# A change to a kernel

A Trainium2 kernel in raw Bass. Each change is traced through the code before it is run; then its result is given, and at the end why.

## The inputs

From the reference program:

~~~python
kernel_name = 'mk_flamingo_gated_d4_seqx_r8_39d388'
~~~

The reference program's inputs, by name, type and shape:

~~~text
x: float32 [32, 64, 128]
ctx_768: float32 [32, 64, 96]
g_xattn: float32 [4]
g_ffn: float32 [4]
L0_xattn_Wq: float32 [128, 128]
L0_xattn_bq: float32 [128]
L0_xattn_Wk: float32 [96, 128]
L0_xattn_bk: float32 [128]
L0_xattn_Wv: float32 [96, 128]
L0_xattn_bv: float32 [128]
L0_ffn_w_gate: float32 [512, 128]
L0_ffn_w_up: float32 [512, 128]
L0_ffn_w_down: float32 [128, 512]
L1_xattn_ln1_g: float32 [128]
L1_xattn_ln1_b: float32 [128]
L1_xattn_ln2_g: float32 [96]
L1_xattn_ln2_b: float32 [96]
L1_xattn_Wq: float32 [128, 128]
L1_xattn_bq: float32 [128]
L1_xattn_Wk: float32 [96, 128]
L1_xattn_bk: float32 [128]
L1_xattn_Wv: float32 [96, 128]
L1_xattn_bv: float32 [128]
L1_xattn_Wo: float32 [128, 128]
L1_xattn_bo: float32 [128]
L1_ffn_gate_w: float32 [16, 128]
L1_ffn_w1: float32 [16, 128, 128]
L1_ffn_w2: float32 [16, 128, 128]
L1_ffn_shared_gu: float32 [256, 128]
L1_ffn_shared_down: float32 [128, 128]
L2_xattn_Wq: float32 [128, 128]
L2_xattn_Wk: float32 [96, 128]
L2_xattn_Wv: float32 [96, 128]
L2_xattn_Wo: float32 [128, 128]
L2_xattn_bo: float32 [128]
L2_ffn_w_gate: float32 [128, 8]
L2_ffn_w1: float32 [8, 128, 256]
L2_ffn_w3: float32 [8, 128, 256]
L2_ffn_w2: float32 [8, 256, 128]
L3_xattn_w_q: float32 [128, 128]
L3_xattn_b_q: float32 [128]
L3_xattn_w_k: float32 [96, 128]
L3_xattn_b_k: float32 [128]
L3_xattn_w_v: float32 [96, 128]
L3_xattn_b_v: float32 [128]
L3_xattn_w_o: float32 [128, 128]
L3_xattn_b_o: float32 [128]
L3_ffn_Wg: float32 [8, 128]
L3_ffn_W1: float32 [8, 352, 128]
L3_ffn_W2: float32 [8, 352, 128]
L3_ffn_W3: float32 [8, 128, 352]
~~~

## The kernel

This version passes the check below. Parts that the changes do not touch are left out, as marked.

~~~python
from contextlib import ExitStack
import numpy as np
import concourse.bass as bass
from concourse import mybir
F32 = mybir.dt.float32
BF16 = mybir.dt.bfloat16
U32 = mybir.dt.uint32
I32 = mybir.dt.int32
ALU = mybir.AluOpType
ACT = mybir.ActivationFunctionType
AX = mybir.AxisListType
P = 128
SEQS, LEN, DIM = 32, 64, 128
CTX = 96
TILES = SEQS * LEN // P
GROUPS = TILES // 4
EPS = 1e-5
HEADS, HEAD = 16, 8
INNER = 512
ROUND = 1.5 * 2.0 ** 23
FAR = -1.0e30
ATT_DEPTH = 8
QFF_DEPTH = 6
C_IDENT, C_HEAD, C_VALUE, C_SEQ, C_IOTA, C_END = 0, 128, 132, 260, 388, 404
# ... lines 25 to 33 left out
class Tile:
    def __init__(self, pair, r, least_pair):
        self.t = pair * 2 + r
        self.par = r % 2
        self.half = pair + r // 2
        self.least = least_pair * 2 + r
def tile_steps(eng, body, depth):
    def steps(pair, least, ends):
        for r in range(2):
            def at(d, r=r):
                tile = Tile(pair, r - d, least)
                if ends and not 0 <= tile.t < TILES:
                    return None
                return tile
            body(at)
    first = (depth + 3) // 2
    for pair in range(first):
        steps(pair, pair, True)
    with eng.Fori(first, TILES // 2) as pair:
        steps(pair, first, False)
    for pair in range(TILES // 2, (TILES + depth + 1) // 2):
        steps(pair, pair, True)
def build(nc, a, out, stop_after=8):
    with ExitStack() as ctx:
        def sb(name, shape, dt=F32):
            return ctx.enter_context(nc.sbuf_tensor(name, shape, dt))
        def sem(name):
            return ctx.enter_context(nc.semaphore(name))
# ... lines 62 to 75 left out
        key_bias4 = sb("key_bias4", [P, 4, 4])
        ctx_nat = sb("ctx_nat", [P, 2, P])
        ctx_norm = sb("ctx_norm", [P, 2, P])
        ctx_all = sb("ctx_all", [P, TILES, CTX])
        xn_all = sb("xn_all", [P, TILES, P])
        stats = sb("stats", [P, 2, TILES, 6])
# ... lines 82 to 101 left out
        on = sb("on", [P, 2, P])
# ... lines 103 to 126 left out
        v1 = xT
        gate_nat = sb("gate_nat", [16, 2, P])
        gate_w = sb("gate_w", [P, 3, 16])
        logit = sb("logit", [P, TILES, 16])
        cent = sb("cent", [P, TILES, 16])
        ex = sb("ex", [P, TILES, 16])
        rmax = sb("rmax", [P, TILES])
        rz = sb("rz", [P, TILES])
        rzi = sb("rzi", [P, TILES])
        best = sb("best", [P, TILES, 8])
        besti = sb("besti", [P, TILES, 8], U32)
        bestf = sb("bestf", [P, TILES, 8])
        wk = sb("wk", [P, TILES, 4])
        hit = sb("hit", [P, TILES, 16])
        hitw = sb("hitw", [P, TILES, 16])
        ew = sb("ew", [P, TILES, 17])
        w_nat = sb("w_nat", [P, 2, 3, 384])
        w_up = sb("w_up", [P, 2, 2, 384])
        w_dn = sb("w_dn", [P, 2, 3, P])
        sg = sb("sg", [P, 2, 512])
        h = sb("h", [P, 2, 3, 512])
        ps = ctx.enter_context(nc.psum_tensor("ps", [P, 8, 512], F32))
        p_score = ps[:, 0:4, 0:256]
        p_oT = ps[:, 4, 0:P]
        p_o = ps[:, 5, 0:288].rearrange("p (m b c) -> p m b c", m=8, b=2)
        p_in = ps[:, 6, 0:256]
        p_qk = ps[:, 6, 0:256]
        p_v = ps[:, 7, 0:256]
        p_y = ps[:, 7, 0:P]
        setup_loaded, later_loaded = sem("setup_loaded"), sem("later_loaded")
        x_loaded, ctx_all_loaded, q_loaded = sem("x_loaded"), sem("ctx_all_loaded"), sem("q_loaded")
        setup_const = sem("setup_const")
        setup_zero = sem("setup_zero")
        setup_pad = sem("setup_pad")
        setup_done, later_done = sem("setup_done"), sem("later_done")
        gates_done = sem("gates_done")
        ctx_loaded = [sem("ctx_loaded0"), sem("ctx_loaded1")]
        ln_link = sem("ln_link")
        xn_ready = sem("xn_ready")
        xnn_ready = sem("xnn_ready")
        row_done, row_copied, x_biased = sem("row_done"), sem("row_copied"), sem("x_biased")
        x_stats, ctx_stats, moe_stats = sem("x_stats"), sem("ctx_stats"), sem("moe_stats")
        in_turned, in_copied = sem("in_turned"), sem("in_copied")
        qk_projected, v_projected = sem("qk_projected"), sem("v_projected")
        qk_copied, v_copied = sem("qk_copied"), sem("v_copied")
        scored, top_ready, centered, exped = sem("scored"), sem("top_ready"), sem("centered"), sem("exped")
        p_turned, p_copied_act, p_copied_dve = sem("p_turned"), sem("p_copied_act"), sem("p_copied_dve")
        attended, sum_inverted, normed = sem("attended"), sem("sum_inverted"), sem("normed")
        o_turned, o_copied, y_done = sem("o_turned"), sem("o_copied"), sem("y_done")
        x_done = sem("x_done")
        qw_step, qw_rounded, qw_turned, qw_copied = sem("qw_step"), sem("qw_rounded"), sem("qw_turned"), sem("qw_copied")
        q_gu_ready, hs_top, hs_floor, q_stats = sem("q_gu_ready"), sem("hs_top"), sem("hs_floor"), sem("q_stats")
        q_down = sem("q_down")
        xq_ready, xq_turned, xq_copied = sem("xq_ready"), sem("xq_turned"), sem("xq_copied")
        gu_ready, silu_done, hid_ready = sem("gu_ready"), sem("silu_done"), sem("hid_ready")
        hs_ready, hq_scaled, hq_ready = sem("hs_ready"), sem("hq_scaled"), sem("hq_ready")
        hq_turned, hq_copied = sem("hq_turned"), sem("hq_copied")
        moe_xn, x_turned, x_copied = sem("moe_xn"), sem("x_turned"), sem("x_copied")
        gate_turned, gate_copied = sem("gate_turned"), sem("gate_copied")
        logits_done, logits_copied = sem("logits_done"), sem("logits_copied")
        route_link, route_asked, route_exp = sem("route_link"), sem("route_asked"), sem("route_exp")
        w_loaded = [sem("w_loaded0"), sem("w_loaded1")]
        w_turned, w_copied = sem("w_turned"), sem("w_copied")
        units_up, units_silu, units_h = sem("units_up"), sem("units_silu"), sem("units_h")
        moe_y, moe_used = sem("moe_y"), sem("moe_used")
        stored = sem("stored")
        x_d = a["x"].rearrange("(t b) s d -> t (b s) d", b=2)
        ctx_d = a["ctx_768"].rearrange("(t b) s d -> t (b s) d", b=2)
        out_d = out.rearrange("(t b) s d -> (b s) t d", b=2)
        class Moe:
            def __init__(self, layer, experts, shared, pieces, turned):
                self.layer, self.experts, self.shared = layer, experts, shared
                self.pieces, self.turned = pieces, turned
                self.passes = experts + shared
                self.units = 4 * len(pieces)
        MOES = {1: Moe(1, 16, 1, [(0, 128)], True),
                2: Moe(2, 8, 0, [(0, 128), (128, 128)], False),
                3: Moe(3, 8, 0, [(0, 128), (128, 128), (256, 96)], True)}
        base_units, base_passes, base_turned, base_loads = {}, {}, {}, {}
        u = p_ = tn = 0
        for L, m in MOES.items():
            base_units[L], base_passes[L], base_turned[L] = u, p_, tn
            u += m.units * m.passes
            p_ += m.passes
            tn += m.passes if m.turned else 0
        LOADS = {1: 2, 2: 3, 3: 7}
        def loads_of(L, n):
            return 3 if L == 1 and n == 0 else LOADS[L]
        for par in range(2):
            c = 0
            for L, m in MOES.items():
                base_loads[L, par] = c
                c += sum(loads_of(L, n) for n in range(par, m.passes, 2))
        def loads_until(L, n, half):
            extra = 1 if L == 1 and n.par == 0 else 0
            return (half + 1) * LOADS[L] + base_loads[L, n.par] + extra
        def x_ready(eng, sub, tile=None):
            if sub == 0:
                return
            L = (sub - 1) // 2
            if sub % 2 == 0 and L >= 1:
                eng.wait_ge(moe_used, 4 * (base_passes[L] + MOES[L].passes))
            else:
                base = {1: 0, 2: 16, 3: 32, 5: 48, 7: 64}[sub]
                eng.wait_ge(x_done, base + (TILES if tile is None else tile.t + 1))
        xn_base = {0: 0, 4: 16, 6: 32}
        x_done_base = {0: 0, 1: 16, 2: 32, 4: 48, 6: 64}
        class Att:
            def __init__(self, L):
                self.L, self.sub, self.base = L, 2 * L, 16 * L
                self.multi = L >= 2
                self.mbase = 16 * (L - 2)
                self.obase = 16 * (L - 1)
                self.scale = [1.0, P ** -0.5, HEAD ** -0.5, HEAD ** -0.5][L]
                self.p_oT, self.p_y, self.p_qk = (p_oT, p_y, p_qk) if self.multi else (ps[:, 1, 0:P], ps[:, 2, 0:P], ps[:, 3, 0:256])
        ATT = [Att(L) for L in range(4)]
        def free_again(eng, s, base, tile, lag, per=1):
            if base + per * (tile.least - lag + 1) > 0:
                eng.wait_ge(s, base + per * (tile.t - lag + 1))
        def att_sync(sp, A, later=None):
            if later:
                later()
            def body(at):
                if (i := at(0)) is not None:
                    free_again(sp, in_turned, A.base, i, 2)
                    sp.dma_start(ctx_nat[:, i.par, 0:CTX], ctx_d[i.t]).then_inc(ctx_loaded[i.par], 16)
            if A.L != 1:
                tile_steps(sp, body, 0)
        def att_vector(dve, A):
            x_ready(dve, A.sub)
            if A.L == 0:
                qff_scales(dve)
                dve.wait_ge(ctx_all_loaded, 16)
            else:
                if A.L == 1:
                    dve.wait_ge(q_stats, TILES)
                else:
                    dve.wait_ge(moe_stats, 4 * (A.L - 1))
                norm_roots(dve, 0)
            dve.wait_ge(row_done, A.L + 1)
            dve.tensor_scalar(bias_row[:, :], ps[:, 7, 0:P], gates[:, A.L:A.L + 1], None, ALU.mult).then_inc(row_copied, 1)
            dve.wait_ge(row_copied, A.L + 1)
            if A.L == 1:
                second = moments[:, 2, :, 1]
                linked_ln(dve, dve.tensor_tensor(second, moments[:, 0, :, 1], rstd[:, 0, :], ALU.mult))
                linked_ln(dve, dve.tensor_tensor(second, second, rstd[:, 0, :], ALU.mult))
                norm_roots(dve, 2)
                linked_ln(dve, dve.tensor_tensor(rstd[:, 2, :], rstd[:, 2, :], rstd[:, 0, :], ALU.mult))
            def body(at):
                if A.multi and (i := at(5)) is not None:
                    dve.wait_ge(p_turned, A.base + i.t + 1)
                    free_again(dve, attended, A.base, i, 2)
                    dve.tensor_copy(probT[:, i.par, 4:8, :], ps[:, 5, :].rearrange("p (m q) -> p m q", q=P)).then_inc(p_copied_dve, 1)
                if A.L >= 1 and (i := at(7)) is not None:
                    dve.wait_ge(y_done, A.obase + i.t + 1)
                    dve.wait_ge(x_biased, A.base + i.t + 1)
                    dve.scalar_tensor_tensor(x[:, i.t, :], A.p_y, gates[:, A.L:A.L + 1], x[:, i.t, :],
                                             ALU.mult, ALU.add).then_inc(x_done, 1)
                if (i := at(0)) is not None:
                    free_again(dve, in_turned, A.base, i, 2)
                    if A.L != 1:
                        norm_tile(dve, A.sub, i)
                    else:
                        r = i.par
                        dve.tensor_scalar(xnn[:, r, :], x[:, i.t, :], moments[:, 0, i.t, 0:1], rstd[:, 2, bass.ds(i.t, 1)],
                                          ALU.subtract, ALU.mult)
                        dve.tensor_scalar(ctx_norm[:, r, 0:CTX], ctx_all[:, i.t, :], moments[:, 1, i.t, 0:1],
                                          rstd[:, 1, bass.ds(i.t, 1)], ALU.subtract, ALU.mult).then_inc(xnn_ready, 1)
                if (i := at(4)) is not None:
# ... lines 296 to 348 left out
                if (i := at(2)) is not None:
                    dve.wait_ge(in_turned, A.base + i.t + 1)
                    dve.tensor_tensor(x[:, i.t, :], x[:, i.t, :], bias_row[:, :], ALU.add).then_inc(x_biased, 1)
                if A.L == 0 and (i := at(0)) is not None:
                    dve.bn_stats(stats[:, 1, i.t, :], ctx_all[:, i.t, :]).then_inc(ctx_stats, 1)
                if (i := at(8)) is not None:
                    dve.wait_ge(x_done, x_done_base[A.sub] + i.t + 1)
                    tile_stats(dve, i, A.base)
            tile_steps(dve, body, ATT_DEPTH)
        ln_links = [0]
        def linked_ln(dve, ins):
# ... lines 360 to 362 left out
        def tile_stats(dve, i, base):
            dve.bn_stats(stats[:, 0, i.t, :], x[:, i.t, :]).then_inc(x_stats, 1)
# ... lines 365 to 368 left out
        def norm_roots(dve, first, last=None):
# ... lines 370 to 377 left out
            some = slice(first, last + 1)
            root, var, half, guess = rstd[:, some, :], nr_a[:, some, :], nr_t[:, some, :], nr_i[:, some, :]
            linked(dve.tensor_scalar(var, moments[:, some, :, 1], EPS, None, ALU.add))
            linked(dve.tensor_scalar(guess, var.bitcast(I32), 1, None, ALU.arith_shift_right))
            linked(dve.tensor_scalar(root.bitcast(I32), guess, -1.0, float(0x5F3759DF), ALU.mult, ALU.add))
            for _ in range(3):
                linked(dve.tensor_tensor(half, var, root, ALU.mult))
                linked(dve.scalar_tensor_tensor(half, half, -0.5, root, ALU.mult, ALU.mult))
                linked(dve.scalar_tensor_tensor(root, half, 1.5, root, ALU.add, ALU.mult))
        def norm_tile(dve, sub, i):
            dve.tensor_scalar(xn[:, i.par, :], x[:, i.t, :], moments[:, 0, i.t, 0:1], rstd[:, 0, bass.ds(i.t, 1)],
                              ALU.subtract, ALU.mult).then_inc(xn_ready, 1)
        def att_scalar(act, A):
            def body(at):
                if (i := at(5)) is not None:
                    act.wait_ge(p_turned, A.base + i.t + 1)
                    free_again(act, attended, A.base, i, 2)
                    if A.multi:
                        act.copy(probT[:, i.par, 0:4, :], ps[:, 4, :].rearrange("p (m q) -> p m q", q=P)).then_inc(p_copied_act, 1)
                    else:
                        act.copy(probT[:, i.par, 0, :], ps[:, 4, 0:P]).then_inc(p_copied_act, 1)
                if (i := at(1)) is not None:
                    r = i.par
                    act.wait_ge(in_turned, A.base + i.t + 1)
                    free_again(act, v_projected, A.base, i, 2)
                    if A.L == 1:
                        act.activation(inT[:, r, 0, :], p_in[:, 0:P], ACT.Identity, bias=ln_col[:, 1:2], scale=ln_col[:, 0:1])
                        act.activation(inT[:, r, 1, :], p_in[:, P:2 * P], ACT.Identity, bias=ln_col[:, 3:4],
                                       scale=ln_col[:, 2:3]).then_inc(in_copied, 1)
                    elif A.multi:
                        act.copy(inT[:, r, 0, :], p_in[:, 0:P])
                        act.copy(ctx2[:, r, :, :, :], p_in[:, P:2 * P].rearrange("p (b k) -> p b k", b=2).unsqueeze(2)
                                 .broadcast_to([P, 2, 2, LEN])).then_inc(in_copied, 1)
                    else:
                        act.copy(inT[:, r, :, :], p_in.rearrange("p (a q) -> p a q", a=2)).then_inc(in_copied, 1)
                if A.L >= 1 and (i := at(6)) is not None:
                    act.wait_ge(o_turned, A.obase + i.t + 1)
                    free_again(act, y_done, A.obase, i, 2)
                    act.copy(oT[:, i.par, :], A.p_oT).then_inc(o_copied, 1)
                if (i := at(4)) is not None:
                    r = i.par
                    act.wait_ge(centered, A.base + i.t + 1)
                    if A.multi:
                        act.activation(prob[:, r, :], prob[:, r, :], ACT.Exp, scale=A.scale).then_inc(exped, 1)
                    else:
                        free_again(act, sum_inverted, A.base, i, 2)
                        act.activation(prob[:, r, 0:P], prob[:, r, 0:P], ACT.Exp, bias=top[:, r, 0:1],
                                       accum_out=rsum[:, r, 0:1]).then_inc(exped, 1)
                if (i := at(2)) is not None:
                    r = i.par
                    act.wait_ge(qk_projected, A.base + i.t + 1)
                    free_again(act, scored, A.base, i, 2)
                    if not A.multi:
                        act.activation(qT[:, r, :], A.p_qk[:, 0:P], ACT.Identity, bias=att_col[:, A.L, 0:1])
                    if A.multi:
                        for g in range(4):
                            rows = slice(32 * g, 32 * g + 32)
                            act.activation(qz[rows, r, g, :], A.p_qk[rows, 0:P], ACT.Identity, bias=att_col[rows, A.L, 0:1])
                        for n in range(4):
                            last = act.activation(kx[:, r, :, n, :], A.p_qk[:, P:2 * P].rearrange("p (b k) -> p b k", b=2),
                                                  ACT.Identity, bias=key_bias4[:, A.L, n:n + 1], scale=head_mask[:, n:n + 1])
                        last.then_inc(qk_copied, 1)
                    else:
                        act.activation(kT[:, r, :], A.p_qk[:, P:2 * P], ACT.Identity, bias=att_col[:, A.L, 1:2]).then_inc(qk_copied, 1)
            tile_steps(act, body, ATT_DEPTH)
        def att_tensor(pe, A):
            wq, wk_, wv, wo = (att_w[:, A.L, n, :] for n in range(4))
            def body(at):
                if (i := at(5)) is not None:
                    r = i.par
                    pe.wait_ge(exped, A.base + i.t + 1)
                    free_again(pe, p_copied_act, A.base, i, 1)
                    if A.multi:
                        free_again(pe, o_copied, A.obase, i, 2)
                        free_again(pe, normed, A.base, i, 1)
                        for m in range(8):
                            last = pe.transpose(ps[:, 4 + m // 4, P * (m % 4):P * (m % 4) + P], prob[:, r, P * m:P * m + P], ident)
                    else:
                        last = pe.transpose(ps[:, 4, 0:P], prob[:, r, 0:P], ident)
                    last.then_inc(p_turned, 1)
                if A.L >= 1 and (i := at(7)) is not None:
                    pe.wait_ge(o_copied, A.obase + i.t + 1)
                    if A.multi:
                        v = at(3)
                        pe.wait_ge(v_copied, A.base + (v.t + 1 if v is not None else TILES))
                    free_again(pe, x_done, x_done_base[A.sub], i, 1)
                    pe.matmul(A.p_y, oT[:, i.par, :], wo, start=True, stop=True).then_inc(y_done, 1)
                if (i := at(1)) is not None:
                    r = i.par
                    if A.L == 1:
                        pe.wait_ge(xnn_ready, i.t + 1)
                    else:
                        pe.wait_ge(xn_ready, xn_base[A.sub] + i.t + 1)
                        pe.wait_ge(ctx_loaded[r], 16 * (8 * (A.L - (A.L > 1)) + i.half + 1))
                    if A.multi:
                        free_again(pe, qk_copied, A.base, i, 2)
                    free_again(pe, in_copied, A.base, i, 1)
                    pe.transpose(p_in[:, 0:P], (xnn if A.L == 1 else xn)[:, r, :], ident)
                    pe.transpose(p_in[:, P:2 * P], (ctx_norm if A.L == 1 else ctx_nat)[:, r, :], ident).then_inc(in_turned, 1)
                if A.L >= 1 and (i := at(6)) is not None:
                    pe.wait_ge(normed, A.base + i.t + 1)
                    if A.multi:
                        p = at(5)
                        pe.wait_ge(p_copied_act, A.base + (p.t + 1 if p is not None else TILES))
                    free_again(pe, o_copied, A.obase, i, 1)
                    pe.transpose(A.p_oT, on[:, i.par, :], ident).then_inc(o_turned, 1)
                def project(i):
                    r = i.par
                    n = at(1) if A.multi else i
                    pe.wait_ge(in_copied, A.base + (n.t + 1 if n is not None else TILES))
                    free_again(pe, qk_copied, A.base, i, 1)
                    pe.matmul(A.p_qk[:, 0:P], wq, inT[:, r, 0, :], start=True, stop=True)
                    keys = ctx2[:, r, :, 0, :] if A.multi else inT[:, r, 1, :]
                    pe.matmul(A.p_qk[:, P:2 * P], wk_, keys, start=True, stop=True).then_inc(qk_projected, 1)
                if not A.multi and (i := at(2)) is not None:
                    project(i)
                if (i := at(5)) is not None:
                    r = i.par
                    pe.wait_ge(p_copied_act, A.base + i.t + 1)
                    pe.wait_ge(v_copied, A.base + i.t + 1)
                    if A.multi:
                        pe.wait_ge(p_copied_dve, A.mbase + i.t + 1)
                        for m in range(8):
                            last = pe.matmul(p_o[:, m, :, :], probT[:, r, m, :], vx[:, i.t, :, m, :], start=True, stop=True)
                    else:
                        free_again(pe, x_done if A.L == 0 else normed, A.base, i, 1)
                        last = pe.matmul(ps[:, 5, 0:P], probT[:, r, 0, :], v1[:, i.t, :], start=True, stop=True)
                    last.then_inc(attended, 1)
                if A.multi and (i := at(2)) is not None:
                    project(i)
                if (i := at(2)) is not None:
# ... lines 509 to 536 left out
            pe.wait_ge(row_copied, A.L + 1)
            tile_steps(pe, body, ATT_DEPTH)
        Q_G, Q_U, Q_T, Q_Y = (0, 1), (2, 3), 4, 6
        p16 = ps[:, 4:6, :].rearrange("p b n -> p (b n)").bitcast(BF16)
        p_xq = p16[:, 0:P]
        p_hq = p16[:, 1024:1024 + 512]
        def qff_scales(dve):
# ... lines 544 to 553 left out
            linked(dve.tensor_scalar(q_mean[:, 6:7], q_mean[:, 2:3], gates[:, 4:5], None, ALU.mult))
        def qff_round_weights(pool):
            link = [0]
            def linked(ins):
                link[0] += 1
                ins.then_inc(qw_rounded, 1)
                pool.wait_ge(qw_rounded, link[0])
            pool.wait_ge(qw_step, 3)
            for n in range(3):
                linked(pool.tensor_scalar(q_tmp[:, n, :], q_nat[:, n, :], q_scale[:, n:n + 1], 1.0, ALU.mult, ALU.min))
                linked(pool.tensor_scalar(q_tmp[:, n, :], q_tmp[:, n, :], -1.0, ROUND, ALU.max, ALU.add))
                linked(pool.tensor_scalar(q_int[:, n, :], q_tmp[:, n, :], -ROUND, None, ALU.add))
        def qff_vector(dve):
            dve.wait_ge(x_stats, TILES)
# ... lines 568 to 584 left out
            dve.wait_ge(q_gu_ready, 1)
            def body(at):
                if (i := at(5)) is not None:
                    dve.wait_ge(q_down, i.t + 1)
                    dve.wait_ge(hs_ready, 2 * i.t + 2)
                    dve.scalar_tensor_tensor(x[:, i.t, :], ps[:, Q_Y + i.par, 0:P], hs_down[:, bass.ds(i.t, 1)], x[:, i.t, :],
                                             ALU.mult, ALU.add).then_inc(x_done, 1)
                if (i := at(3)) is not None:
                    r = i.par
                    dve.wait_ge(hq_scaled, i.t + 1)
                    free_again(dve, hq_turned, 0, i, 2)
                    dve.tensor_scalar(hq[:, r, :], hq_t[:, r, :], -ROUND, None, ALU.add).then_inc(hq_ready, 1)
                if (i := at(1)) is not None:
                    r = i.par
                    dve.wait_ge(silu_done, i.t + 1)
                    free_again(dve, hq_scaled, 0, i, 2)
                    dve.scalar_tensor_tensor(hid[:, r, :], ps[:, Q_U[r], :], q_gu[:, i.t, 1:2], sil[:, r, :],
                                             ALU.mult, ALU.mult).then_inc(hid_ready, 1)
                if (i := at(1)) is not None:
                    r = i.par
                    dve.wait_ge(hid_ready, i.t + 1)
                    dve.tensor_reduce(hs_col[:, r, 0:1], hid[:, r, :], AX.X, ALU.max, apply_absolute_value=True).then_inc(hs_top, 1)
                if (i := at(6)) is not None:
                    dve.wait_ge(x_done, 16 + i.t + 1)
                    dve.bn_stats(stats[:, 0, i.t, :], x[:, i.t, :]).then_inc(q_stats, 1)
                if (i := at(1)) is not None:
                    r = i.par
                    dve.wait_ge(hs_top, i.t + 1)
                    dve.tensor_scalar(hs_col[:, r, 1:2], hs_col[:, r, 0:1], EPS, 1.0 / 127.0, ALU.max, ALU.mult).then_inc(hs_floor, 1)
                if (i := at(1)) is not None:
                    r = i.par
                    dve.wait_ge(hs_floor, i.t + 1)
                    dve.reciprocal(hs_inv[:, r:r + 1], hs_col[:, r, 1:2]).then_inc(hs_ready, 1)
                    dve.tensor_scalar(hs_down[:, bass.ds(i.t, 1)], hs_col[:, r, 1:2], q_mean[:, 6:7], None, ALU.mult).then_inc(hs_ready, 1)
            tile_steps(dve, body, QFF_DEPTH)
        def qff_turn_weights(act):
            for n in range(3):
                act.wait_ge(qw_turned, n + 2)
                act.copy(qw[:, n, :], p16[:, 1024 * (n % 2):1024 * (n % 2) + 512]).then_inc(qw_copied, 1)
        def qff_scalar(act):
            for g in range(4):
                act.wait_ge(xq_turned, g + 1)
                act.copy(xqT[:, 4 * g:4 * g + 4, :], p16[:, 1024 * (g % 2):1024 * (g % 2) + 512].rearrange("p (t q) -> p t q", q=P)).then_inc(xq_copied, 1)
            act.wait_ge(q_gu_ready, 1)
            def body(at):
                if (i := at(2)) is not None:
                    r = i.par
                    act.wait_ge(hs_ready, 2 * i.t + 2)
                    free_again(act, hq_ready, 0, i, 2)
                    act.activation(hq_t[:, r, :], hid[:, r, :], ACT.Identity, bias=round_col[:, 0:1], scale=hs_inv[:, r:r + 1]).then_inc(hq_scaled, 1)
                if (i := at(0)) is not None:
                    r = i.par
                    act.wait_ge(gu_ready, i.t + 1)
                    free_again(act, hid_ready, 0, i, 2)
                    act.activation(sil[:, r, :], ps[:, Q_G[r], :], ACT.Silu, scale=q_gu[:, i.t, 0:1]).then_inc(silu_done, 1)
                if (i := at(3)) is not None:
                    act.wait_ge(hq_turned, i.t + 1)
                    free_again(act, q_down, 0, i, 2)
                    act.copy(hqT[:, i.par, :, :], p_hq.rearrange("p (c q) -> p c q", q=P)).then_inc(hq_copied, 1)
            tile_steps(act, body, QFF_DEPTH)
        round_col = sb("round_col", [P, 1])
        def qff_sum_tensor(pe):
            pe.wait_ge(qw_step, 1)
            pe.matmul(ps[:, 3, 0:4], ones[:, :], q_sum[:, 0:4], start=True, stop=True).then_inc(qw_turned, 1)
        def qff_prepare_tensor(pe):
            for n in range(3):
                pe.wait_ge(qw_rounded, 3 * n + 3)
                if n == 2:
                    pe.wait_ge(qw_copied, 1)
                for c in range(4):
                    src = q_int[:, n, P * c:P * c + P]
                    last = pe.transpose(p16[:, 1024 * (n % 2) + P * c:1024 * (n % 2) + P * c + P], src, ident16[:, :])
                last.then_inc(qw_turned, 1)
        def qff_tensor(pe):
            x_ready(pe, 1)
            pe.wait_ge(qw_copied, 3)
            for g in range(4):
                pe.wait_ge(xq_ready, g + 1)
                if g >= 2:
                    pe.wait_ge(xq_copied, g - 1)
                for j in range(4):
                    last = pe.transpose(p16[:, 1024 * (g % 2) + P * j:1024 * (g % 2) + P * j + P], xq[:, 4 * g + j, :], ident16[:, :])
                last.then_inc(xq_turned, 1)
            pe.wait_ge(xq_copied, 4)
            def body(at):
                if (i := at(0)) is not None:
                    r = i.par
                    free_again(pe, hid_ready, 0, i, 2)
                    pe.matmul(ps[:, Q_G[r], :], xqT[:, i.t, :], qw[:, 0, :], start=True, stop=True)
                    pe.matmul(ps[:, Q_U[r], :], xqT[:, i.t, :], qw[:, 1, :], start=True, stop=True).then_inc(gu_ready, 1)
                if (i := at(4)) is not None:
                    r = i.par
                    pe.wait_ge(hq_copied, i.t + 1)
                    free_again(pe, x_done, 16, i, 2)
                    for c in range(4):
                        last = pe.matmul(ps[:, Q_Y + r, 0:P], hqT[:, r, c, :], qw[:, 2, P * c:P * c + P], start=(c == 0), stop=(c == 3))
                    last.then_inc(q_down, 1)
                if (i := at(3)) is not None:
                    pe.wait_ge(hq_ready, i.t + 1)
                    free_again(pe, hq_copied, 0, i, 1)
                    for c in range(4):
                        last = pe.transpose(p_hq[:, P * c:P * c + P], hq[:, i.par, P * c:P * c + P], ident16[:, :])
                    last.then_inc(hq_turned, 1)
            tile_steps(pe, body, QFF_DEPTH)
        BANK_T, BANK_G, BANK_U, BANK_Y = 0, (2, 3), (4, 5), (6, 7)
        class Pass:
            def __init__(self, n, par, half, least):
                self.n, self.par, self.half, self.least = n, par, half, least
            def next(self):
                return Pass(self.n + 1, 1 - self.par, self.half + self.par, self.least + 1)
        def expert_passes(eng, M, body):
            def fixed(n):
                body(Pass(n, n % 2, n // 2, n), n + 1 < M.passes)
            fixed(0)
            fixed(1)
            ends = (M.passes - 1) // 2
            with eng.Fori(1, ends) as pair:
                for r in range(2):
                    body(Pass(pair * 2 + r, r, pair, 2 + r), True)
            for n in range(2 * ends, M.passes):
                fixed(n)
        def weights_sync(sp, M, n, more=True):
            L, r = M.layer, n.par
            if L == 2:
                wait_free(sp, moe_y, 4 * base_passes[L], 4, n)
                for k, name in enumerate(("L2_ffn_w1", "L2_ffn_w3")):
                    sp.dma_start(w_up[:, r, k, 0:256], a[name][n.n]).then_inc(w_loaded[r], 16)
                sp.dma_start(w_dn[:, r, 0:2, :], a["L2_ffn_w2"][n.n].rearrange("(c p) d -> p c d", p=P)).then_inc(w_loaded[r], 16)
                return
            if L == 3 and n.least >= 2:
                wait_free(sp, w_turned2, 0, 1, n)
            else:
                wait_free(sp, w_turned, base_turned[L], 1, n)
            if L == 1:
                if isinstance(n.n, int) and n.n == 0:
                    gu = a["L1_ffn_shared_gu"]
                    sp.dma_start(w_nat[:, r, 0, 0:P], gu[0:P, :]).then_inc(w_loaded[r], 16)
                    sp.dma_start(w_nat[:, r, 1, 0:P], gu[P:2 * P, :]).then_inc(w_loaded[r], 16)
                    sp.dma_start(w_nat[:, r, 2, 0:P], a["L1_ffn_shared_down"]).then_inc(w_loaded[r], 16)
                else:
                    sp.dma_start(w_nat[:, r, 0, 0:P], a["L1_ffn_w1"][n.n - 1]).then_inc(w_loaded[r], 16)
                    sp.dma_start(w_nat[:, r, 2, 0:P], a["L1_ffn_w2"][n.n - 1]).then_inc(w_loaded[r], 16)
                return
            for k, name in enumerate(("L3_ffn_W1", "L3_ffn_W2")):
                for c, (off, size) in enumerate(M.pieces):
                    sp.dma_start(w_nat[0:size, r, k, P * c:P * c + P], a[name][n.n, off:off + size, :]).then_inc(w_loaded[r], 16)
            sp.dma_start(w_nat[:, r, 2, 0:352], a["L3_ffn_W3"][n.n]).then_inc(w_loaded[r], 16)
        def wait_free(eng, s, base, per, n, lag=2):
            if base + per * (n.least - lag + 1) > 0:
                eng.wait_ge(s, base + per * (n.n - lag + 1))
        def moe_sync(sp, M):
            L = M.layer
            if L == 2:
                sp.wait_ge(moe_y, 4 * base_passes[2])
                sp.wait_ge(w_copied, base_turned[2])
            expert_passes(sp, M, lambda n, more: weights_sync(sp, M, n))
        def turn_weights(pe, M, n):
            L, r = M.layer, n.par
            if not M.turned:
                return
            pe.wait_ge(w_loaded[r], 16 * loads_until(L, n, n.half))
            wait_free(pe, w_copied, base_turned[L], 1, n, 1)
            shared = L == 1 and isinstance(n.n, int) and n.n == 0
            if L == 3:
                for k in range(2):
                    for c, (off, size) in enumerate(M.pieces):
                        pe.transpose(ps[:, BANK_T + k, off:off + size], w_nat[0:size, r, k, P * c:P * c + P], ident[0:size, 0:size])
                last = pe.transpose(ps[:, BANK_T, 352:480], w_nat[:, r, 2, 0:P], ident)
                last = pe.transpose(ps[:, BANK_T + 1, 352:480], w_nat[:, r, 2, P:2 * P], ident)
                last.then_inc(w_turned, 1)
            else:
                last = pe.transpose(ps[:, BANK_T, 0:P], w_nat[:, r, 0, 0:P], ident)
                if shared:
                    last = pe.transpose(ps[:, BANK_T, P:2 * P], w_nat[:, r, 1, 0:P], ident)
                last = pe.transpose(ps[:, BANK_T + 1, 0:P], w_nat[:, r, 2, 0:P], ident)
                last.then_inc(w_turned, 1)
        def moe_tensor(pe, M):
            L, nc_ = M.layer, len(M.pieces)
            ub, yb, sub = base_units[L], 4 * base_passes[L], 2 * L + 1
            x_ready(pe, sub)
            if L != 2:
                k = 0 if L == 1 else 1
                pe.transpose(ps[:, 7, 0:16], gate_nat[:, k, :], ident[0:16, 0:16]).then_inc(gate_turned, 1)
                pe.wait_ge(gate_copied, k + 1)
            for g in range(4):
                pe.wait_ge(moe_xn, 4 * (L - 1) + g + 1)
                if g >= 2:
                    pe.wait_ge(x_copied, 4 * (L - 1) + g - 1)
                for j in range(4):
                    last = pe.transpose(ps[:, BANK_G[g % 2], P * j:P * j + P], xn_all[:, 4 * g + j, :], ident)
                last.then_inc(x_turned, 1)
            for g in range(4):
                pe.wait_ge(x_copied, 4 * (L - 1) + g + 1)
                for t in range(4 * g, 4 * g + 4):
                    last = pe.matmul(ps[:, BANK_Y[1], 16 * t:16 * t + 16], xT[:, t, :], gate_w[:, L - 1, :], start=True, stop=True)
            last.then_inc(logits_done, 1)
            turn_weights(pe, M, Pass(0, 0, 0, 0))
            def body(n, more):
                r = n.par
                if M.turned:
                    pe.wait_ge(w_copied, base_turned[L] + n.n + 1)
                else:
                    pe.wait_ge(w_loaded[r], 16 * loads_until(L, n, n.half))
                up = L != 1 or (isinstance(n.n, int) and n.n == 0)
                def down(g):
                    pe.wait_ge(units_h, ub + M.units * n.n + nc_ * (g + 1))
                    if g == 1 and isinstance(n.n, int) and n.n == 0:
                        pe.wait_ge(logits_copied, L)
                    wait_free_group(pe, moe_used, yb, n, g, 2)
                    for j in range(4):
                        for c, (off, size) in enumerate(M.pieces):
                            last = pe.matmul(ps[:, BANK_Y[g % 2], P * j:P * j + P], h[0:size, g % 2, c, P * j:P * j + P],
                                             w_dn[0:size, r, c, :], start=(c == 0), stop=(c == nc_ - 1))
                    last.then_inc(moe_y, 1)
                for g in range(4):
                    for c, (off, size) in enumerate(M.pieces):
                        k = g * nc_ + c
                        if ub + M.units * n.least + k - 1 > ub:
                            pe.wait_ge(units_h, ub + M.units * n.n + k - 1)
                        s = k % 2
                        rhs = xT[:, 4 * g:4 * g + 4, :].rearrange("p t q -> p (t q)")
                        last = pe.matmul(ps[0:size, BANK_G[s], :], w_up[:, r, 0, off:off + size], rhs, start=True, stop=True)
                        if up:
                            last = pe.matmul(ps[0:size, BANK_U[s], :], w_up[:, r, 1, off:off + size], rhs, start=True, stop=True)
                        last.then_inc(units_up, 1)
                    if g:
                        down(g - 1)
                if more:
                    turn_weights(pe, M, n.next())
                down(3)
            expert_passes(pe, M, body)
        def wait_free_group(eng, s, base, n, g, lag):
            if base + 4 * n.least + g - lag + 1 > 0:
                eng.wait_ge(s, base + 4 * n.n + g - lag + 1)
        def moe_scalar(act, M):
            L, nc_ = M.layer, len(M.pieces)
            ub, yb = base_units[L], 4 * base_passes[L]
            if L != 2:
                k = 0 if L == 1 else 1
# ... lines 824 to 831 left out
            if L < 3:
# ... lines 833 to 835 left out
                else:
                    act.activation(rz[:, :], rmax[:, :], ACT.Tanh, scale=0.5).then_inc(route_exp, 1)
            def body(n, more):
                r = n.par
                up = L != 1 or (isinstance(n.n, int) and n.n == 0)
                for g in range(4):
                    for c, (off, size) in enumerate(M.pieces):
                        k = g * nc_ + c
                        act.wait_ge(units_up, ub + M.units * n.n + k + 1)
                        if up:
                            if ub + M.units * n.least + k - 1 > 0:
                                act.wait_ge(units_h, ub + M.units * n.n + k - 1)
                            act.activation(sg[0:size, k % 2, :], ps[0:size, BANK_G[k % 2], :], ACT.Silu).then_inc(units_silu, 1)
                        else:
                            wait_free_group(act, moe_y, yb, n, g, 2)
                            act.activation(h[0:size, g % 2, c, :], ps[0:size, BANK_G[k % 2], :], ACT.Silu).then_inc(units_h, 1)
                if more:
                    copy_weights(act, M, n.next())
            expert_passes(act, M, body)
        def copy_weights(act, M, n):
            L, r = M.layer, n.par
            if not M.turned:
                return
            act.wait_ge(w_turned, base_turned[L] + n.n + 1)
            wait_free(act, moe_y, 4 * base_passes[L], 4, n)
            if L == 3:
                act.copy(w_up[:, r, 0, 0:352], ps[:, BANK_T, 0:352])
# ... lines 863 to 875 left out
        def turn_weights(pe, M, n):
            plain_turn(pe, M, n)
            if M.layer == 3:
                pe.wait_ge(w_part, n.n + 1)
                pe.transpose(ps[0:96, BANK_T, 0:P], w_nat[:, n.par, 2, 256:352], ident).then_inc(w_turned2, 1)
        def moe_vector(dve, M):
            L, nc_ = M.layer, len(M.pieces)
            ub, yb, sub = base_units[L], 4 * base_passes[L], 2 * L + 1
            K, E = {1: 4, 2: 2, 3: 2}[L], M.experts
            dve.wait_ge(x_stats, 16 * (L + 1))
# ... lines 886 to 938 left out
            link_base[L + 1] = link[0]
            def body(n, more):
                up = L != 1 or (isinstance(n.n, int) and n.n == 0)
                def add(g):
                    dve.wait_ge(moe_y, yb + 4 * n.n + g + 1)
                    wait_free(dve, moe_used, yb + g, 4, n, 1) if n.least else None
                    for j in range(4):
                        t = 4 * g + j
                        last = dve.scalar_tensor_tensor(x[:, t, :], ps[:, BANK_Y[g % 2], P * j:P * j + P], ew[:, t, bass.ds(n.n, 1)],
                                                        x[:, t, :], ALU.mult, ALU.add)
                    last.then_inc(moe_used, 1)
                    if not more and L < 3:
                        dve.wait_ge(moe_used, yb + 4 * n.n + g + 1)
                        for t in range(4 * g, 4 * g + 4):
                            last = dve.bn_stats(stats[:, 0, t, :], x[:, t, :])
                        last.then_inc(moe_stats, 1)
                for g in range(4):
                    for c, (off, size) in enumerate(M.pieces):
                        k = g * nc_ + c
                        if up:
                            dve.wait_ge(units_silu, sb_[L] + M.units * n.n + k + 1)
                            wait_free_group(dve, moe_y, yb, n, g, 2)
                            dve.tensor_tensor(h[0:size, g % 2, c, :], sg[0:size, k % 2, :], ps[0:size, BANK_U[k % 2], :],
                                              ALU.mult).then_inc(units_h, 1)
                    if g:
                        add(g - 1)
                add(3)
            expert_passes(dve, M, body)
        link_base = {1: 0}
        sb_ = {1: 0, 2: 4, 3: 4 + 8 * 8}
        NAMES = {0: ("L0_xattn_Wq", "L0_xattn_Wk", "L0_xattn_Wv", None),
# ... lines 970 to 972 left out
        COLS = [(0, 0, "L0_xattn_bq"), (0, 1, "L0_xattn_bk"), (1, 0, "L1_xattn_bq"), (1, 1, "L1_xattn_bk"),
                (3, 0, "L3_xattn_b_q"), (3, 1, "L3_xattn_b_k")]
        ROWS = [(0, 0, "L0_xattn_bv"), (1, 0, "L1_xattn_bv"), (1, 1, "L1_xattn_bo"), (2, 1, "L2_xattn_bo"),
                (3, 0, "L3_xattn_b_v"), (3, 1, "L3_xattn_b_o")]
        SETUP = 16 * (3 + 3 + 3)
        LATER = 16 * (12 + 4 + 5 + 4 + 3 + 3)
# ... lines 979 to 982 left out
        def setup_sync(sp):
# ... lines 984 to 988 left out
            def weights(L):
                for k, name in enumerate(NAMES[L]):
                    if name:
                        rows = P if k in (0, 3) else CTX
                        load(att_w[0:rows, L, k, :], a[name])
                for l, k, name in COLS:
# ... lines 995 to 1000 left out
            load(const[:, :], a["const"])
            sp.dma_start(ctx_all[:, :, :], a["ctx_768"].rearrange("(t b) s d -> (b s) t d", b=2)).then_inc(ctx_all_loaded, 16)
            load(gates[:, 0:4], row("g_xattn").broadcast_to([P, 4]))
            load(gates[:, 4:8], row("g_ffn").broadcast_to([P, 4]))
# ... lines 1005 to 1009 left out
            sp.dma_start(q_nat[:, 2, :], a["L0_ffn_w_down"]).then_inc(q_loaded, 16)
            n[0], signal[0] = 0, later_loaded
            def later():
                for L in range(1, 4):
                    weights(L)
                for L, name in ((1, "L1_xattn_bv"), (3, "L3_xattn_b_v"), (0, "L0_xattn_bv")):
                    load(value_col[:, L:L + 1], column(name))
                load(ln_col[:, 0:1], column("L1_xattn_ln1_g"))
                load(ln_col[:, 1:2], column("L1_xattn_ln1_b"))
                load(ln_col[0:CTX, 2:3], column("L1_xattn_ln2_g"))
                load(ln_col[0:CTX, 3:4], column("L1_xattn_ln2_b"))
                load(gate_nat[:, 0, :], a["L1_ffn_gate_w"])
                load(gate_nat[0:8, 1, :], a["L3_ffn_Wg"])
                load(gate_w[:, 1, 0:8], a["L2_ffn_w_gate"])
                assert n[0] == LATER, (n, LATER)
            return later
        def setup_pool(pool):
            pool.memset(att_w[:, :, :, :], 0.0)
            pool.memset(att_col[:, :, :], 0.0)
            pool.memset(ones[:, :], 1.0)
            pool.memset(ln_col[:, :], 0.0)
            pool.memset(gate_nat[:, :, :], 0.0)
            pool.memset(gate_w[:, :, :], 0.0).then_inc(setup_zero, 3)
            pool.memset(ctx_nat[:, :, :], 0.0)
            pool.memset(ctx_norm[:, :, :], 0.0)
            pool.memset(round_col[:, :], ROUND)
            pool.memset(q_sum[:, :], 0.0)
            pool.memset(qz[:, :, :, :], 0.0)
            pool.memset(vx[:, :, :, :, :], 0.0).then_inc(setup_pad, 1)
        def setup_norms(dve):
            dve.wait_ge(x_loaded, 16)
            all_stats(dve, x)
            norm_roots(dve, 0)
        def setup_vector(dve):
            dve.wait_ge(setup_loaded, SETUP)
            dve.wait_ge(setup_pad, 1)
            dve.tensor_copy(ident16[:, :], ident).then_inc(setup_done, 1)
            dve.tensor_copy(vx[:, :, :, :, 16:18].rearrange("p t b m j -> p (t b) m j"),
                            value_mask.rearrange("p (m j e) -> p m j e", j=2, e=HEAD)[:, :, :, 0].unsqueeze(1)
                            .broadcast_to([P, 2 * TILES, 8, 2]))
        def later_pool(pool):
            pool.wait_ge(later_loaded, LATER)
            for L in range(2, 4):
                pool.tensor_scalar(key_bias4[:, L, :], head_mask, att_col[:, L, 1:2], None, ALU.mult)
            for L in (1, 3):
                ins = pool.tensor_scalar(value_bias[:, L, :], ones[:, :], value_col[:, L:L + 1], None, ALU.mult)
            ins.then_inc(later_done, 1)
        block = ctx.enter_context(nc.Block())
        @block.sync
        def _(sp):
            later = setup_sync(sp)
            sp.wait_ge(setup_pad, 1)
            for L in range(4):
                if 2 * L < stop_after:
                    att_sync(sp, ATT[L], later if L == 0 else None)
                if L and 2 * L + 1 < stop_after:
                    moe_sync(sp, MOES[L])
            for g in range(4):
                if stop_after == 8:
                    sp.wait_ge(moe_used, 4 * (base_passes[3] + 7) + g + 1)
                else:
                    x_ready(sp, stop_after)
                sp.dma_start(out_d[:, 4 * g:4 * g + 4, :], x[:, 4 * g:4 * g + 4, :]).then_inc(stored, 16)
            sp.wait_ge(stored, 64)
        @block.gpsimd
        def _(pool):
            setup_pool(pool)
            qff_round_weights(pool)
            later_pool(pool)
        @block.scalar
        def _(act):
            act.wait_ge(setup_loaded, SETUP)
            act.activation(gates[:, :], gates[:, :], ACT.Tanh).then_inc(gates_done, 1)
            for L in range(4):
                if 2 * L < stop_after:
                    att_scalar(act, ATT[L])
                if L == 0:
                    act.wait_ge(later_loaded, LATER)
                    act.wait_ge(later_done, 1)
                    qff_turn_weights(act)
                if 2 * L + 1 < stop_after:
                    qff_scalar(act) if L == 0 else moe_scalar(act, MOES[L])
        @block.tensor
        def _(pe):
            pe.wait_ge(setup_loaded, SETUP)
            pe.wait_ge(setup_pad, 1)
            for L in range(4):
                if 2 * L < stop_after:
                    att_tensor(pe, ATT[L])
                if L == 0:
                    x_ready(pe, 1)
                    pe.wait_ge(later_loaded, LATER)
                    pe.wait_ge(later_done, 1)
                    pe.wait_ge(setup_done, 1)
                    qff_prepare_tensor(pe)
                if 2 * L + 1 < stop_after:
                    qff_tensor(pe) if L == 0 else moe_tensor(pe, MOES[L])
        @block.vector
        def _(dve):
            setup_norms(dve)
            setup_vector(dve)
            dve.wait_ge(gates_done, 1)
            for L in range(4):
                if 2 * L < stop_after:
                    att_vector(dve, ATT[L])
                if 2 * L + 1 < stop_after:
                    qff_vector(dve) if L == 0 else moe_vector(dve, MOES[L])
_INS = ["x", "ctx_768", "g_xattn", "g_ffn",
        "L0_xattn_Wq", "L0_xattn_bq", "L0_xattn_Wk", "L0_xattn_bk", "L0_xattn_Wv", "L0_xattn_bv",
        "L0_ffn_w_gate", "L0_ffn_w_up", "L0_ffn_w_down",
        "L1_xattn_ln1_g", "L1_xattn_ln1_b", "L1_xattn_ln2_g", "L1_xattn_ln2_b",
        "L1_xattn_Wq", "L1_xattn_bq", "L1_xattn_Wk", "L1_xattn_bk", "L1_xattn_Wv", "L1_xattn_bv",
        "L1_xattn_Wo", "L1_xattn_bo",
        "L1_ffn_gate_w", "L1_ffn_w1", "L1_ffn_w2", "L1_ffn_shared_gu", "L1_ffn_shared_down",
        "L2_xattn_Wq", "L2_xattn_Wk", "L2_xattn_Wv", "L2_xattn_Wo", "L2_xattn_bo",
        "L2_ffn_w_gate", "L2_ffn_w1", "L2_ffn_w3", "L2_ffn_w2",
        "L3_xattn_w_q", "L3_xattn_b_q", "L3_xattn_w_k", "L3_xattn_b_k", "L3_xattn_w_v", "L3_xattn_b_v",
        "L3_xattn_w_o", "L3_xattn_b_o",
        "L3_ffn_Wg", "L3_ffn_W1", "L3_ffn_W2", "L3_ffn_W3"]
STOP = 8
def kernel(**inputs):
    import numpy as _np
    import concourse.bacc as _bacc
    from concourse import mybir as _mybir
    from concourse.bass_utils import run_bass_kernel_spmd as _run
    nc = _bacc.Bacc("TRN2", target_bir_lowering=False, num_devices=1)
    arrays, aps = {}, {}
    for name in _INS + ["const"]:
        a = constants() if name == "const" else _np.ascontiguousarray(inputs[name])
        arrays[f"in_{name}_dram"] = a
        aps[name] = nc.dram_tensor(f"in_{name}_dram", a.shape, _mybir.dt.from_np(a.dtype), kind="ExternalInput").ap()
    out = nc.dram_tensor("out_0_dram", (SEQS, LEN, DIM), F32, kind="ExternalOutput").ap()
# ... lines 1142 to 1145 left out
~~~

## The check

Each version is built for the chip and then run in the instruction-level simulator with its race detector on. The run must end, and the outputs must be finite and agree with the reference within bounds. A version can fail by a data race, a semaphore race, a deadlock, NaN or inf, wrong values, a read of memory that it has not written, or a refusal by the build. The simulator fills memory that was never written with NaN and refuses most reads of bytes that still belong to an earlier tile. The race detector takes semaphore waits and drains, with what follows from them, as order. Queue order serves between TensorE's matmuls and transposes, except in the row-tile case below; on another engine it does not order a compute instruction's write after an earlier compute instruction's read, whatever the distance. It also counts as data races, when nothing orders them, two engines on one PSUM bank and 32-partition quadrant, reads included; two matmuls from different row tiles of one tiling mode into one bank and quadrant; and two Pool instructions in which different Q7 cores both read or both write the same 16 partitions, the cores being counted from each operand's start partition. A wait on an engine's compute instruction covers its earlier compute instructions. Most reads of SBUF or PSUM bytes last written under another tensor's name are refused, padding included.

## Change 1, to the kernel above

~~~diff
--- before.py
+++ after.py
@@ -161,6 +161,7 @@
         setup_done, later_done = sem("setup_done"), sem("later_done")
         gates_done = sem("gates_done")
         ctx_loaded = [sem("ctx_loaded0"), sem("ctx_loaded1")]
+        ctx_placed = sem("ctx_placed")
         ln_link = sem("ln_link")
         xn_ready = sem("xn_ready")
         xnn_ready = sem("xnn_ready")
@@ -243,15 +244,18 @@
         def free_again(eng, s, base, tile, lag, per=1):
             if base + per * (tile.least - lag + 1) > 0:
                 eng.wait_ge(s, base + per * (tile.t - lag + 1))
-        def att_sync(sp, A, later=None):
-            if later:
-                later()
+        def att_sync(sp, A):
             def body(at):
                 if (i := at(0)) is not None:
                     free_again(sp, in_turned, A.base, i, 2)
                     sp.dma_start(ctx_nat[:, i.par, 0:CTX], ctx_d[i.t]).then_inc(ctx_loaded[i.par], 16)
-            if A.L != 1:
-                tile_steps(sp, body, 0)
+            tile_steps(sp, body, 0)
+        def att_pool(pool, A):
+            def body(at):
+                if (i := at(0)) is not None:
+                    free_again(pool, in_turned, A.base, i, 2)
+                    pool.tensor_copy(ctx_nat[:, i.par, 0:CTX], ctx_all[:, i.t, :]).then_inc(ctx_placed, 1)
+            tile_steps(pool, body, 0)
         def att_vector(dve, A):
             x_ready(dve, A.sub)
             if A.L == 0:
@@ -468,7 +472,10 @@
                         pe.wait_ge(xnn_ready, i.t + 1)
                     else:
                         pe.wait_ge(xn_ready, xn_base[A.sub] + i.t + 1)
-                        pe.wait_ge(ctx_loaded[r], 16 * (8 * (A.L - (A.L > 1)) + i.half + 1))
+                        if A.L == 0:
+                            pe.wait_ge(ctx_loaded[r], 16 * (i.half + 1))
+                        else:
+                            pe.wait_ge(ctx_placed, A.mbase + i.t + 1)
                     if A.multi:
                         free_again(pe, qk_copied, A.base, i, 2)
                     free_again(pe, in_copied, A.base, i, 1)
@@ -1060,8 +1067,9 @@
             later = setup_sync(sp)
             sp.wait_ge(setup_pad, 1)
             for L in range(4):
-                if 2 * L < stop_after:
-                    att_sync(sp, ATT[L], later if L == 0 else None)
+                if L == 0:
+                    att_sync(sp, ATT[0])
+                    later()
                 if L and 2 * L + 1 < stop_after:
                     moe_sync(sp, MOES[L])
             for g in range(4):
@@ -1076,16 +1084,20 @@
             setup_pool(pool)
             qff_round_weights(pool)
             later_pool(pool)
+            for L in (2, 3):
+                if 2 * L < stop_after:
+                    att_pool(pool, ATT[L])
         @block.scalar
         def _(act):
             act.wait_ge(setup_loaded, SETUP)
             act.activation(gates[:, :], gates[:, :], ACT.Tanh).then_inc(gates_done, 1)
             for L in range(4):
+                if L == 1:
+                    act.wait_ge(later_loaded, LATER)
+                    act.wait_ge(later_done, 1)
                 if 2 * L < stop_after:
                     att_scalar(act, ATT[L])
                 if L == 0:
-                    act.wait_ge(later_loaded, LATER)
-                    act.wait_ge(later_done, 1)
                     qff_turn_weights(act)
                 if 2 * L + 1 < stop_after:
                     qff_scalar(act) if L == 0 else moe_scalar(act, MOES[L])
@@ -1094,13 +1106,14 @@
             pe.wait_ge(setup_loaded, SETUP)
             pe.wait_ge(setup_pad, 1)
             for L in range(4):
+                if L == 1:
+                    pe.wait_ge(later_loaded, LATER)
+                    pe.wait_ge(later_done, 1)
                 if 2 * L < stop_after:
                     att_tensor(pe, ATT[L])
                 if L == 0:
+                    pe.wait_ge(setup_done, 1)
                     x_ready(pe, 1)
-                    pe.wait_ge(later_loaded, LATER)
-                    pe.wait_ge(later_done, 1)
-                    pe.wait_ge(setup_done, 1)
                     qff_prepare_tensor(pe)
                 if 2 * L + 1 < stop_after:
                     qff_tensor(pe) if L == 0 else moe_tensor(pe, MOES[L])
~~~

### Trace

1. The diff, in order.
 - A new semaphore `ctx_placed`.
 - `att_sync` loses `later` and the `A.L != 1` test, and now serves L0 only.
 - A new `att_pool` copies `ctx_all[:, i.t, :]` into `ctx_nat[:, i.par, 0:CTX]` and increments `ctx_placed`.
 - `att_tensor` waits on `ctx_loaded[r]` in L0 and on `ctx_placed` in L2 and L3.
 - The sync block runs `att_sync(ATT[0])`, `later()`, then `moe_sync` for L1, L2, L3 with nothing between.
 - The gpsimd block appends `att_pool` for L2 and L3.
 - The scalar and tensor blocks move the `later_loaded`/`later_done` waits from after L0 attention to the start of L1; `setup_done` now precedes `x_ready(pe, 1)`.

2. Is the Pool copy legal and its source right? Source and destination are both SBUF, F32, 128 partitions by 96 elements, starting at partition 0, so each Q7 core stays on its own 16 partitions. `ctx_all` is loaded as `(b s) t d` and `ctx_d[i.t]` was `(b s) d`, so the bytes agree. Columns 96 to 127 of `ctx_nat` keep the Pool memset zeros, and PE waits on `setup_pad`. The DMA writing `ctx_all` is waited for by DVE in L0 (`dve.wait_ge(ctx_all_loaded, 16)`), whose later `xnn_ready` increments feed PE, whose `in_turned` feeds Pool. The read is covered.

3. `ctx_nat` slot reuse. For L2, `A.base` = 32, so tile t waits for `in_turned` >= 31 + t.
 - t = 0: 31, which lies late in L1, after every L0 read of `ctx_nat`. L1 reads `ctx_norm`. The L0 DMAs were waited for by PE through `ctx_loaded`.
 - t = 8: 39, so L2 tiles 0 to 6 are turned; slot 0 was last read by tile 6.
 - t = 15: 46, tiles 0 to 13 turned; slot 1 last held tile 13.
 PE waits for `ctx_placed` >= `A.mbase + i.t + 1`: 1 to 16 in L2, 17 to 32 in L3. Pool supplies exactly 32. `tile_steps` with depth 0 peels pair 0, loops pairs 1 to 7, and has no tail. No cycle: PE tile t needs copy t, which needs only turn t - 2.

4. Does the moved `later()` starve L0? SP's L0 loop waits only on `in_turned`. PE and ACT used to wait on `later_loaded` only after L0 attention, so the printed L0 path does not need it. Some attention lines are left out, and nothing is assumed about them. `later()` then issues and Pool's `later_pool` can complete before L1.

5. Do the moved waits leave the quantised FFN unguarded? `qff_scalar` reads `round_col`, a Pool memset before the `vx` memset that carries `setup_pad`. ACT waits on `qw_turned` from PE, and PE waited on `setup_pad`, which covers the earlier Pool memsets. `ident16` is still guarded by `setup_done`, and `q_int` by `qw_rounded`. In L1, `value_bias` and the attention weights are read after PE's and ACT's new waits, and PE's projections carry that order to DVE.

6. The removed blocks on SP: which waits went with them? Old L2 and L3 `att_sync` held SP with `free_again(sp, in_turned, A.base, i, 2)`: up to 46 before `moe_sync(2)`, and 47 to 62 before `moe_sync(3)`. Reaching 47 or more required L2's attention to finish, and values past 48 required L3's attention to be running, hence L2's MoE to be complete. Both boundaries need a test.

7. Boundary L1 to L2. `moe_sync` for L2 opens with `sp.wait_ge(moe_y, 4 * base_passes[2])` = 68 and `w_copied` >= 17. All L1 passes have then used `w_up`, `w_dn` and their loads. That boundary is closed by its own waits.

8. Boundary L2 to L3, memory. L3 loads write `w_nat`, last read by L1's transposes. `wait_free(sp, w_turned, base_turned[3], 1, n)` asks for 17 + 0 - 1 = 16 at pass 0 and 17 at pass 1. L1 pass 16 also uses slot 0, which 16 alone would not cover, but SP already saw `w_copied` >= 17. So the `w_nat` bytes are free.

9. Boundary L2 to L3, semaphores. Both layers increment `w_loaded[r]`. Loads on parity 1: L1 passes 1, 3 to 15 give 16; L2 passes 1, 3, 5, 7 give 12. PE's wait for L2 pass 7 is `16 * loads_until` = 16 * (4 * 3 + 16) = 448. Parity 0: L1 gives 3 + 16 = 19, and L2 pass 6 is waited for at 16 * 31 = 496.

10. SP's run at the end of L2. Pass 6 loads issue at `moe_y` >= 68 + 20 = 88. Pass 7 loads issue at 92, when passes 0 to 5 are done. Then `moe_sync(3)` starts: pass 0 needs `w_turned` >= 16 and pass 1 needs 17, both long since true. SP therefore issues seven DMAs on `w_loaded[0]` and seven on `w_loaded[1]` with no wait for pass 6 or pass 7.

11. Can another wait order these? SP has none between pass 7's three DMAs and L3 pass 1's seven; `w_turned2` is only for passes from 2 on. So while PE waits for 448 on `w_loaded[1]`, at 400 from earlier loads, up to 48 + 112 units are in flight, and L3's increments can supply the missing 48. The Trainium skill's DMA page says that DMAs in flight sharing one semaphore can satisfy a wait before the earlier one has landed, and that completion is not FIFO per issuing engine. Issue order on SP is no help. The same holds for 496 on `w_loaded[0]`: pass 6's completion is not established when `moe_y` reaches 92.

12. Was this present before? SP then stood in L3's `att_sync`, whose `in_turned` waits reached 62, after L2's MoE had consumed pass 7. PE's 448 and 496 waits had finished before any L3 weight increment. The removed block was the only separator.

13. Weighing. The context copy and the moved setup waits close. The fault is at the L2 to L3 weight loads: the 448 wait on `w_loaded[1]` can be met by L3 pass 1's increments, structurally on every schedule. Its consequence could be PE reading `w_up` or `w_dn` early, but the ambiguous wait is the direct fault. Expected: a semaphore race.

Verdict before the run: it fails with a semaphore race (chance of passing: 6 in 100).

### Result

The version failed with a semaphore race.

~~~text
SemaphoreRace: SP (I-215) increments semaphore 173:w_loaded0 from 496 to 512 and is not ordered after PE (I-4609)'s wait for it >= 496, which can be met by SP (I-207) (incremented it to 464), SP (I-208) (incremented it to 480), SP (I-209) (incremented it to 496) and also by SP (I-208) (incremented it to 480), SP (I-209) (incremented it to 496) and this update: on hardware the wait may pass after either.
~~~

## Trying a fix

Steps 10 and 11 found it: SP's I-215 is the first L3 pass 0 load, taking `w_loaded0` from 496 to 512 beside pass 6's I-207 to I-209. A repair must hold both parities' L3 loads until PE has passed its 496 and 448 waits.

~~~diff
--- before.py
+++ after.py
@@ -745,4 +745,6 @@
                 sp.wait_ge(moe_y, 4 * base_passes[2])
                 sp.wait_ge(w_copied, base_turned[2])
+            if L == 3:
+                sp.wait_ge(moe_y, 4 * base_passes[3])
             expert_passes(sp, M, lambda n, more: weights_sync(sp, M, n))
         def turn_weights(pe, M, n):
~~~

`4 * base_passes[3]` is 100, the increment of the last `down(3)` of L2, which PE issues after its waits for 496 and 448. Every L3 load then follows both waits. L2 needs no L3 load to reach 100, so no cycle appears. The copies of `att_pool` in L3 and the moved `later()` may still hide a second fault, since the first run need not have checked past this one, but their counts agree. Chance of passing: 88 in 100.

The patched version passed the check.

The run confirms that ordering L3's loads after L2's last `moe_y` closes the race, with no second fault behind it; the patched version was not run on a chip. It cures the fault but gives up the overlap of L3's first loads with L2's last pass. 97 would have covered both waits. "A repair must hold both parities' L3 loads" is too strong: separate completion semaphores for L3 would also serve.

## Why change 1 failed

An increment that a wait did not count is safe when it is ordered after the wait, or after the increments that the wait counted. L3's `att_sync` on SP had supplied the first; SP's issue order supplies neither. The rule is the race detector's, and the DMA page that step 11 cites supports it with stale data observed on trn2. A chip could thus let PE read `w_up` or `w_dn` early (not run).

The trace in hindsight. The forecast was right; steps 9 to 12 decided it. Step 6 is false in "Reaching 47 or more required L2's attention to finish": L2's turns count 33 to 48, so 47 is tile 14's turn and tile 15's is 48. The argument survives, since the waits run to 62.

Step 13 puts the 448 wait on `w_loaded[1]` first, while the message reports the other parity, which steps 9 and 11 also gave. The 448 case follows from the same code but is not named.

Steps 4 and 5 rested partly on left-out attention lines; the patched version, which keeps those moves and the Pool copy, settles them for the check.

To carry over. When a block is removed from a queue that issues DMAs, list its waits and check whether one of them kept a later layer's loads from incrementing a shared completion semaphore before the earlier layer's waits on it had passed, or before the loads that those waits count had landed.
